# A change to a kernel

A Trainium2 kernel in raw Bass. Each change is traced through the code before it is run; then its result is given, and at the end why.

## The inputs

The reference program's inputs, by name, type and shape:

~~~text
x: float32 [8, 1024, 512]
condB_zX: float32 [8]
condB_zY: float32 [8]
condB_zR: float32 [8]
itok_B_0_2: int32 [8]
itok_B_0_7: int32 [8]
itok_B_0_6: int32 [8]
L1_cond_W1: float32 [512, 128]
L1_cond_b1: float32 [128]
L1_cond_v: float32 [128]
L2_cond_weight: float32 [8, 512, 512]
L2_cond_bias: float32 [8, 512]
L3_cond_down_w: float32 [8, 512, 128]
L3_cond_down_b: float32 [8, 128]
L3_cond_up_w: float32 [8, 128, 512]
L3_cond_up_b: float32 [8, 512]
L3_cond_ln_g: float32 [8, 512]
L3_cond_ln_b: float32 [8, 512]
~~~

## The kernel

This version passes the check below. Parts that the changes do not touch are left out, as marked.

~~~python
from contextlib import ExitStack
import numpy as np
import concourse.bass as bass
from concourse import mybir
F32 = mybir.dt.float32
F32R = mybir.dt.float32r
I32 = mybir.dt.int32
ALU = mybir.AluOpType
ACT = mybir.ActivationFunctionType
AX = mybir.AxisListType
P = 128
BIG = -1.0e30
EPS = 1e-5
TABLE = 7
Z_X, Z_Y, CENTRE, MINUS_R, IS_PREFIX, IS_POSTFIX, IS_CLOZE = range(7)
def wait_past(eng, sem, count):
    if isinstance(count, int) and count <= 0:
        return
    eng.wait_ge(sem, count)
class Chain:
    def __init__(self, sem, per_batch):
        self.sem, self.per_batch, self.n = sem, per_batch, 0
    def start(self):
        assert self.n in (0, self.per_batch)
        self.n = 0
    def mark(self, ins):
        ins.then_inc(self.sem, 1)
        self.n += 1
    def wait(self, eng, batch):
        eng.wait_ge(self.sem, batch * self.per_batch + self.n)
def build(nc, x, condB_zX, condB_zY, condB_zR, itok_B_0_2, itok_B_0_7, itok_B_0_6,
          L1_W1, L1_b1, L1_v, L2_w, L2_b, L3_dw, L3_db, L3_uw, L3_ub, L3_g, L3_b, out):
    B, S, D = x.shape
    A = L1_W1.shape[1]
    NJ = S // P
    KD = D // P
    NC = NJ // 2
    NSUB, NPROF = L2_w.shape[0], L3_dw.shape[0]
    assert A == P and NJ == 8 and KD == 4
    HALF = S // 2
    NB = NJ * NJ
    MASK = P + NB + NJ
    YB, XB, OB = 3, 2, 4
    with ExitStack() as ctx:
        def sb(name, shape, dt=F32):
            return ctx.enter_context(nc.sbuf_tensor(name, shape, dt))
        def ps(name, cols):
            return ctx.enter_context(nc.psum_tensor(name, [P, cols], F32))
        def sem(name):
            return ctx.enter_context(nc.semaphore(name))
# ... lines 51 to 76 left out
        for q in range(2):
            with nc.sbuf_tensor(f"x1t{q}", [P, KD, S], F32) as a:
                x1t.append(a)
            x2l.append(sb(f"x2l{q}", [P, KD, S], F32R))
            with nc.sbuf_tensor(f"x1{q}", [P, KD, NJ, P], F32) as a:
# ... lines 82 to 98 left out
        bias_all = sb("bias_all", [P, D])
# ... lines 100 to 115 left out
        NF = 5
        front_ps = ctx.enter_context(nc.psum_tensor("front_ps", [P, NF, 512], F32))
# ... lines 118 to 122 left out
        W_PARTS = ((0, 1), (2,), (3,))
        w_ps = (pair_b, cbank, pair_a[:, 0:D])
        SN, ZG = cbank[:, 0:NJ], cbank[:, NJ:2 * NJ]
        BZ = pair_a[:, 512:513]
        GROUPS = ((0, 3), (3, 6), (6, 8))
        GROUP_BANK = ((0, 1, 2), (3, 4, 2))
        GROUP_ORDER = (2, 0, 1)
        NG = len(GROUPS)
        off = [0]
        def cols(n):
            off[0] += n
            return small[:, off[0] - n:off[0]]
        MI = cols(NJ)
        MDIAG, MCAR, M, NEGM = cols(NJ), cols(NJ), cols(NJ), cols(NJ)
        KM = cols(NB)
        ARG = cols(2 * NJ + NB)
        EX = cols(2 * NJ + NB)
        E_ROW, KAP, ALH = EX[:, 0:NJ], EX[:, NJ:NJ + NB], EX[:, NJ + NB:]
        ZD, CC, ZT, RZ, AL = cols(NJ), cols((KD + 1) * NJ), cols(NJ), cols(NJ), cols(NJ)
# ... lines 142 to 147 left out
        beside_made = sem("beside_made")
        rows_summed = sem("rows_summed")
        rows_taken = sem("rows_taken")
        const_made = sem("const_made")
        table_made = sem("table_made")
        cur_ready = sem("cur_ready")
        wt_loaded = sem("wt_loaded")
        row_loaded = sem("row_loaded")
        up_loaded = sem("up_loaded")
        halo = sem("halo")
        c_done = sem("c_done")
        pool_a = sem("pool_a")
        scaled_rows = sem("scaled_rows")
        around = sem("around")
        own_done = sem("own_done")
        l0_done = sem("l0_done")
        xt_ps = sem("xt_ps")
        x1t_ready = sem("x1t_ready")
        h_ps = sem("h_ps")
        th_ready = sem("th_ready")
        sc_ps = sem("sc_ps")
        sn_ps = sem("sn_ps")
        sb_read = sem("sb_read")
        arg_ready = sem("arg_ready")
        ex_ready = sem("ex_ready")
        negm_ready = sem("negm_ready")
        p_exp = sem("p_exp")
        g_ps = sem("g_ps")
        cc_ready = sem("cc_ready")
        al_ready = sem("al_ready")
        pn_ready = sem("pn_ready")
        al_ps = sem("al_ps")
        pt_ps = sem("pt_ps")
        alb_ready = sem("alb_ready")
        pt_ready = sem("pt_ready")
        p_mm = sem("p_mm")
        x2s = sem("x2s")
        x2h_ready = sem("x2h_ready")
        x2l_ready = sem("x2l_ready")
        wn_ready = sem("wn_ready")
        v_ps = sem("v_ps")
        vh_ready = sem("vh_ready")
        vl_ready = sem("vl_ready")
        bz_ps = sem("bz_ps")
        bz_ready = sem("bz_ready")
        wt_ps = sem("wt_ps")
        wth_ready = sem("wth_ready")
        wtl_ready = sem("wtl_ready")
        wuh_ready = sem("wuh_ready")
        wul_ready = sem("wul_ready")
        bias_h = sem("bias_h")
        bias_ready = sem("bias_ready")
        g_loaded = sem("g_loaded")
        z_ps = sem("z_ps")
        zf_ready = sem("zf_ready")
        zl_ready = sem("zl_ready")
        y_ps = sem("y_ps")
        bias_ps = sem("bias_ps")
        bias_kept = sem("bias_kept")
        y_seeded = sem("y_seeded")
        x3_ready = sem("x3_ready")
        u_ps = sem("u_ps")
        y_free = sem("y_free")
        last_sum = sem("last_sum")
        last_stored = [sem(f"last_stored{i}") for i in range(OB)]
        mv_ready = sem("mv_ready")
        ve_ready = sem("ve_ready")
        rstd_ready = sem("rstd_ready")
        scaled = sem("scaled")
        dve_opening = sem("dve_opening")
        dve_front = sem("dve_front")
        dve_back = sem("dve_back")
        dve_setup = sem("dve_setup")
        pool_own = sem("pool_own")
        x_loaded = [sem(f"x_loaded{c}") for c in range(NC)]
        below_added = [sem(f"below_added{c}") for c in range(NC)]
        base_stored = [sem(f"base_stored{i}") for i in range(XB)]
        stored = [sem(f"stored{i}") for i in range(OB)]
        CREDIT = NJ
        LAST, FIRST_LAST = B - 1, 2
        SEEDED = (3, 4, 5, 6)
        CONST_DMAS, SCALAR_DMAS, CONST_MADE = 3, 4, 3
        X_DMAS = [5] + [2] * (NC - 1)
        BELOW_DMAS = [1] * (NC - 1) + [4]
        def before(t, ring):
            return t - ring if t >= ring else max(u for u in range(NJ) if u % ring == t % ring) - NJ
        def half(h):
            return slice(h * HALF, (h + 1) * HALF)
        def blk(j):
            return slice(j * P, (j + 1) * P)
        def run(eng, program):
            program(None, None, 0, 1)
            program(None, 0, 1, 0)
            for i in range(B - 2):
                program(i, i + 1, i + 2, 1 - i % 2)
            program(B - 2, B - 1, None, 1)
            program(B - 1, None, None, 0)
        block = ctx.enter_context(nc.Block())
        @block.sync
        def _(sp):
            def col(a):
                return a.rearrange("(p o) -> p o", o=1)
            def spread(a):
                return a.rearrange("(o b) -> o b", o=1).to_broadcast([P, B])
            def load_scalars():
                for q, z in enumerate((condB_zX, condB_zY, condB_zR)):
                    sp.dma_start(raw3[:, q, :], spread(z)).then_inc(scalars_in, 16)
                sp.dma_start(tok_i[:, :], spread(itok_B_0_2)).then_inc(scalars_in, 16)
            def load_first(c):
                r0 = c * 2 * P
                sp.dma_start(xn[:, c, :, 1:D + 1], x[0:1, r0:r0 + 2 * P, :].rearrange(
                    "b (j p) d -> p (b j) d", p=P)).then_inc(x_loaded[c], 16)
            def load_edges():
                first = x[0:1, :, :].rearrange("b p d -> (b p) d")
                for lo, hi, src in ((0, 1, first[1:2, :]), (1, NJ, first[P - 1:S - P:P, :]),
                                    (NJ, 2 * NJ - 1, first[P:S:P, :]), (2 * NJ - 1, 2 * NJ, first[S - 2:S - 1, :])):
                    sp.dma_start(edges[lo:hi, :], src).then_inc(edges_in, 16)
            def load_constants():
                sp.dma_start(w1[:, :, :], L1_W1.rearrange("(k p) a -> p k a", p=P)).then_inc(const_in, 16)
                sp.dma_start(b1_col[:, :], col(L1_b1)).then_inc(const_in, 16)
                sp.dma_start(v_col[:, :], col(L1_v)).then_inc(const_in, 16)
            def load_x(n, c):
                r0, size = c * 2 * P, 2 * P
                wait_past(sp, l0_done, NC * (n - 1) + c + 1)
                def get(dst, lo, hi):
                    src = x[bass.ds(n, 1), lo:hi, :]
                    if hi - lo == size:
                        src = src.rearrange("b (j p) d -> p (b j) d", p=P)
                    else:
                        src = src.rearrange("b p d -> p (b d)")
                    sp.dma_start(dst, src).then_inc(x_loaded[c], 16)
                if c == 0:
                    get(xu[1:113, c, 0, :], 0, 112)
                    get(xu[113:P, c, 0, :], 112, P - 1)
                    get(xu[0:1, c, 0, :], 1, 2)
                    get(xu[:, c, 1, :], P - 1, 2 * P - 1)
                else:
                    get(xu[:, c, :, :], r0 - 1, r0 - 1 + size)
                get(xn[:, c, :, 1:D + 1], r0, r0 + size)
            def token(tok, n, count):
                return sp.value_load(tok.rearrange("(o b) -> o b", o=1)[:, bass.ds(n, 1)],
                                     min_val=0, max_val=count - 1)
            def load_rows(n):
                subject = token(itok_B_0_7, n, NSUB)
                profile = token(itok_B_0_6, n, NPROF)
                wait_past(sp, bias_ready, n)
                sp.wait_ge(table_made, 1)
                for i, (a, token_value) in enumerate(((L3_ub, profile), (L3_b, profile), (L2_b, subject))):
                    for p in (i, P // 2 + i):
                        sp.dma_start(rows[p:p + 1, :], a[bass.ds(token_value, 1), :]).then_inc(row_loaded, 16)
                wait_past(sp, wul_ready, n)
                sp.dma_start(wu[:, :], L3_uw[bass.ds(profile, 1), :, :].rearrange("s p h -> p (s h)")
                             ).then_inc(up_loaded, 16)
            def load_linear(n):
                subject = token(itok_B_0_7, n, NSUB)
                profile = token(itok_B_0_6, n, NPROF)
                wait_past(sp, wt_ps, 3 * n)
                wait_past(sp, bz_ps, n)
                sp.dma_start(wn[:, :, :], L2_w[bass.ds(subject, 1), :, :].rearrange(
                    "s (k p) h -> p (s k) h", p=P)).then_inc(wt_loaded, 16)
                sp.dma_start(wd[:, :, :], L3_dw[bass.ds(profile, 1), :, :].rearrange(
# ... lines 309 to 314 left out
            def load_scale(n, q):
                profile = token(itok_B_0_6, n, NPROF)
                wait_past(sp, y_free, NJ * (n - 1) + CREDIT)
                sp.dma_start(g_row[:, q, :], L3_g[bass.ds(profile, 1), :].to_broadcast([P, D])
                             ).then_inc(g_loaded, 16)
            def load(n, q):
                load_rows(n)
                load_linear(n)
                load_scale(n, q)
                for c in range(NC):
                    load_x(n + 1, c)
# ... lines 326 to 347 left out
            def link(ins):
                own[0] += 1
                ins.then_inc(pool_own, 1)
                pool.wait_ge(pool_own, own[0])
# ... lines 352 to 385 left out
                def add(dst, lo, hi):
                    src = x[bass.ds(m, 1), lo:hi, :]
                    if hi - lo == size:
                        src = src.rearrange("b (j p) d -> p (b j) d", p=P)
                    else:
                        src = src.rearrange("b p d -> p (b d)")
                    pool.dma_start(dst, src, accum_op=ALU.add).then_inc(below_added[c], 16)
# ... lines 393 to 399 left out
            def left_and_right(m, c):
                pool.wait_ge(halo, NC * m + c + 1)
                wait_past(pool, l0_done, NC * m + c - 1)
                pool.tensor_tensor(xd[:, c % 2, :, :], xn[:, c, :, 0:D], xn[:, c, :, 2:D + 2],
                                   ALU.add).then_inc(pool_a, 1)
            def first_left_and_right(c):
                pool.wait_ge(halo, c + 1)
                wait_past(pool, scaled_rows, c - 1)
                pool.tensor_tensor(xd[:, c % 2, :, :], xn[:, c, :, 0:D], xn[:, c, :, 2:D + 2],
                                   ALU.add).then_inc(pool_a, 1)
            def bias_rest(n, q):
                pool.wait_ge(wul_ready, n + 1)
                pool.wait_ge(bias_h, n + 1)
                rest = bias[P // 2:P, q, :]
                pool.tensor_tensor(rest, rows[P // 2:P, :], rest.bitcast(F32),
                                   ALU.subtract).then_inc(bias_ready, 1)
                pool.wait_ge(bias_ready, n + 1)
            def root(b, t):
                r = t % OB
                pool.wait_ge(ve_ready, NJ * b + t + 1)
                pool.tensor_tensor(rstd[:, r:r + 1], ve[:, r:r + 1], minus_half[:, :],
                                   ALU.pow).then_inc(rstd_ready, 1)
            def finish(b, t):
                pool.wait_ge(scaled, NJ * b + t + 1)
                pool.wait_ge(base_stored[t % XB], 16 * (NJ // XB * b + t // XB) + 32)
                pool.dma_start(out[bass.ds(b, 1), blk(t), :].rearrange("b p d -> p (b d)"),
                               o_sb[:, t % OB, :], accum_op=ALU.add).then_inc(stored[t % OB], 16)
            def left_and_right_behind(m, c):
                pool.wait_ge(around, NC * (m - 1) + c)
                left_and_right(m, c)
            def rest_up(n, q):
                pool.wait_ge(wuh_ready, n + 1)
                pool.tensor_tensor(wul[:, q, :], wu[:, :], wuh[:, q, :].bitcast(F32),
                                   ALU.subtract).then_inc(wul_ready, 1)
            def rest_x2(n, q, k):
                pool.wait_ge(x2h_ready, KD * n + k + 1)
                pool.wait_ge(x2s, NG * (KD * n + k + 1))
                pool.tensor_tensor(x2l[q][:, k, :], x2f[:, k % 2, :], x2h[q][:, k, :].bitcast(F32),
                                   ALU.subtract).then_inc(x2l_ready, 1)
# ... lines 439 to 506 left out
            def open_slots():
                for slot in range(OB):
                    pool.dma_start(o_sb[0:1, slot, :], L3_g[0:1, :]).then_inc(stored[slot], 16)
# ... lines 510 to 512 left out
        def _(pe):
            mm = pe.matmul
            def split_product(dst, parts, first, last):
                for q, (lhs, rhs) in enumerate(parts):
                    ins = mm(dst, lhs, rhs, start=first and q == 0, stop=last and q == len(parts) - 1,
                             skip_group_check=True)
                return ins
            def transpose_x1(n, q, c):
                pe.wait_ge(l0_done, NC * n + c + 1)
                wait_past(pe, *((wtl_ready, 3 * n - 2), (wtl_ready, 3 * n), (x1t_ready, NC * n + 1),
                                (x1t_ready, NC * n + 2))[c])
                pair = (pair_b, pair_a)[c % 2]
                for k in range(KD):
                    for j in range(2):
                        ins = pe.transpose(pair[:, k * 2 * P + j * P:k * 2 * P + (j + 1) * P],
                                           x1[q][:, k, 2 * c + j, :], ident[:, :])
                ins.then_inc(xt_ps, 1)
            def sum_rows(t):
                pe.wait_ge(x_loaded[t // 2], 16)
                if t >= 4:
                    pe.wait_ge(rows_taken, (1, 2, 3, 5)[t - 4])
                mm(row_ps[t], beside, xn[:, t // 2, t % 2, 1:D + 1], start=True, stop=False, skip_group_check=True)
                if t == 0:
                    pe.wait_ge(ends_made, 1)
                    pe.wait_ge(edges_in, 64)
                mm(row_ps[t], ends[:, t, :], edges, start=False, stop=True, skip_group_check=True
                   ).then_inc(rows_summed, 1)
            def score_hidden(n, q, h):
                pe.wait_ge(x1t_ready, NC * n + 2 * h + 2)
                if h == 0:
                    wait_past(pe, x2s, KD * NG * n)
                    wait_past(pe, wtl_ready, 3 * n - 1)
                for k in range(KD):
                    ins = mm(hidden_ps[h], w1[:, k, :], x1t[q][:, k, half(h)],
                             start=k == 0, stop=k == KD - 1)
                ins.then_inc(h_ps, 1)
            def spread_scores(n, h):
                pe.wait_ge(th_ready, 2 * n + h + 1)
                pe.wait_ge(x1t_ready, NC * n + 3)
                mm(pair_b[:, half(h)], v_col[:, 0:1].to_broadcast([P, P]), th[:, half(h)], start=True, stop=True
                   ).then_inc(sc_ps, 1)
            def scores_by_row(n):
                pe.wait_ge(th_ready, 2 * n + 2)
                for j in range(NJ):
                    ins = mm(SN[:, j:j + 1], th[:, blk(j)], v_col[:, :], start=True, stop=True)
                ins.then_inc(sn_ps, 1)
            def down_through_w(n):
                pe.wait_ge(wn_ready, n + 1)
                pe.wait_ge(th_ready, 2 * n + 2)
                for hb in range(KD):
                    for ob in range(KD):
                        ins = mm(pair_a[:, blk(hb)], wn[:, ob, blk(hb)], wd[:, ob, :],
                                 start=ob == 0, stop=ob == KD - 1)
                ins.then_inc(v_ps, 1)
                for ob in range(KD):
                    ins = mm(BZ, wd[:, ob, :], b_col[:, ob:ob + 1], start=ob == 0, stop=ob == KD - 1)
                ins.then_inc(bz_ps, 1)
            def block_sums(n):
                pe.wait_ge(ex_ready, n + 1)
                mm(ZG, ones[:, :], E_ROW, start=True, stop=True).then_inc(g_ps, 1)
            def transpose_w(n, part):
                if part == 0:
                    pe.wait_ge(x2s, KD * NG * (n + 1))
                for hb in W_PARTS[part]:
                    if hb == 3:
                        pe.wait_ge(zf_ready, 4 * n + 4)
                    for ob in range(KD):
                        ins = pe.transpose(w_ps[part][:, (hb - W_PARTS[part][0]) * D + ob * P:
                                                      (hb - W_PARTS[part][0]) * D + (ob + 1) * P],
                                           wn[:, ob, blk(hb)], ident[:, :])
                ins.then_inc(wt_ps, 1)
            def transpose_p(n, h):
                pe.wait_ge(pn_ready, 2 * n + h + 1)
                pe.wait_ge(vl_ready, n + 1)
                pe.wait_ge(bz_ready, n + 1)
                for j in range(4 * h, 4 * h + 4):
                    ins = pe.transpose(pair_a[:, blk(j)], pn[:, blk(j)], ident[:, :])
                ins.then_inc(pt_ps, 1)
            def transpose_alpha(n):
                pe.wait_ge(al_ready, n + 1)
                pe.wait_ge(sb_read, 2 * n + 2)
                for j in range(NJ):
                    ins = pe.transpose(pair_b[:, blk(j)], AL[:, j:j + 1].to_broadcast([P, P]), ident[:, :])
                ins.then_inc(al_ps, 1)
            def pool_blocks(n, q, k, groups):
                for g in groups:
                    j0, j1 = GROUPS[g]
                    last = [NG * u + GROUP_ORDER.index(v) for u in range(k) for v in range(NG)
                            if GROUP_BANK[u % 2][v] == GROUP_BANK[k % 2][g]]
                    if last:
                        pe.wait_ge(x2s, KD * NG * n + max(last) + 1)
                    elif k == 0 and g < 2:
                        pe.wait_ge(pt_ready, 2 * n + g + 1)
                    else:
                        pe.wait_ge(alb_ready, n + 1)
                    for j in range(j0, j1):
                        o = (j - j0) * (P + 1)
                        ins = mm(front_ps[:, GROUP_BANK[k % 2][g], o:o + P + 1], x1[q][:, k, j, :],
                                 pt[:, j, :], start=True, stop=True)
                if g == NG - 1:
                    ins.then_inc(p_mm, 1)
            def adapter_down(n, q):
                pe.wait_ge(x2s, KD * NG * n + 3 * NG)
                pe.wait_ge(vl_ready, n + 1)
                for h, ks in ((0, (0, 1, 2)), (1, (0, 1, 2)), (0, (3,)), (1, (3,))):
                    for k in ks:
                        if h == 0:
                            pe.wait_ge(x2l_ready, KD * n + k + 1)
                        ins = split_product(pair_a[:, half(h)], (
                            (vh[:, k, :], x2h[q][:, k, half(h)]), (vl[:, k, :], x2h[q][:, k, half(h)]),
                            (vh[:, k, :], x2l[q][:, k, half(h)])), k == 0, k == KD - 1)
                    if k == KD - 1:
                        ins.then_inc(z_ps, 1)
            def linear(b, q, t):
                y = ys[t % YB]
                if t == 0:
                    pe.wait_ge(bias_ready, b + 1)
                if t < 2 or t == 7:
                    pe.wait_ge(y_free, NJ * b + before(t, YB) + 1 + CREDIT)
                    mm(y[:, :], rows_on[:, 0, :], bias[:, q, :], start=True, stop=False, skip_group_check=True)
                elif t == 2:
                    pe.wait_ge(bias_kept, b + 1)
                else:
                    pe.wait_ge(y_seeded, len(SEEDED) * b + SEEDED.index(t) + 1)
                for k in range(KD):
                    if t == 0 and k != 1:
                        pe.wait_ge(wtl_ready, 3 * b + (1, 1, 2, 3)[k])
                    ins = split_product(y[:, :], (
                        (x2h[q][:, k, blk(t)], wth[:, k, :]), (x2h[q][:, k, blk(t)], wtl[:, k, :]),
                        (x2l[q][:, k, blk(t)], wth[:, k, :])), False, k == KD - 1)
                ins.then_inc(y_ps, 1)
            def spread_bias(n, q):
                pe.wait_ge(bias_ready, n + 1)
                pe.wait_ge(y_free, NJ * n + before(2, YB) + 1 + CREDIT)
                mm(ys[2][:, :], rows_on[:, 0, :], bias[:, q, :], start=True, stop=False, skip_group_check=True
                   ).then_inc(bias_ps, 1)
            def adapter_up(b, q, t):
                y = ys[t % YB]
                pe.wait_ge(x3_ready, NJ * b + t + 1)
                if t == 0:
                    pe.wait_ge(wul_ready, b + 1)
                if t % (NJ // 2) == 0:
                    pe.wait_ge(zl_ready, 2 * b + t // (NJ // 2) + 1)
                mm(y[:, :], rows_on[:, 1, :], bias[:, q, :], start=False, stop=False, skip_group_check=True)
                ins = split_product(y[:, :], (
                    (zh[:, blk(t)], wuh[:, q, :]), (zh[:, blk(t)], wul[:, q, :]),
                    (zl[:, blk(t)], wuh[:, q, :])), False, True)
                ins.then_inc(u_ps, 1)
            def program(b, n, m, q):
                if n is None and m is None:
                    adapter_up(b, 1 - q, 3)
                    linear(b, 1 - q, 4)
                    linear(b, 1 - q, 5)
                    adapter_up(b, 1 - q, 4)
                    linear(b, 1 - q, 6)
                    adapter_up(b, 1 - q, 5)
                    adapter_up(b, 1 - q, 6)
                    linear(b, 1 - q, 7)
                    adapter_up(b, 1 - q, 7)
                    return
                if n is None and b is None:
                    pe.wait_ge(dve_setup, 1)
                    for _ in range(3):
                        mm(cbank, rows[:, 0:P], rows[:, :], start=True, stop=True)
                    pe.wait_ge(beside_made, 1)
                    for t in range(6):
                        sum_rows(t)
                    pe.wait_ge(const_made, 1)
                    transpose_x1(m, 1 - q, 0)
                    sum_rows(6)
                    transpose_x1(m, 1 - q, 1)
                    sum_rows(7)
                    transpose_x1(m, 1 - q, 2)
                    pe.wait_ge(const_in, 16 * CONST_DMAS)
                    pe.wait_ge(rows_taken, 4)
                    score_hidden(m, 1 - q, 0)
                    transpose_x1(m, 1 - q, 3)
                    score_hidden(m, 1 - q, 1)
                    spread_scores(m, 0)
                    spread_scores(m, 1)
                    scores_by_row(m)
                    down_through_w(m)
                    pe.wait_ge(const_made, CONST_MADE)
                    block_sums(m)
                    transpose_p(m, 0)
                    return
                if n is not None:
                    transpose_alpha(n)
                    transpose_p(n, 1)
                if b is not None:
                    adapter_up(b, 1 - q, 3)
                if n is not None:
                    pool_blocks(n, q, 0, (0,))
                    pool_blocks(n, q, 0, (1,))
                    pool_blocks(n, q, 0, (2,))
                if b is not None:
                    linear(b, 1 - q, 4)
                if n is not None:
                    pool_blocks(n, q, 1, (0, 1))
                    pool_blocks(n, q, 1, (2,))
                    pool_blocks(n, q, 2, (0, 1))
                if b is not None:
                    adapter_up(b, 1 - q, 4)
                if n is not None:
                    pool_blocks(n, q, 2, (2,))
                if b is not None:
                    linear(b, 1 - q, 5)
                if n is not None:
                    pool_blocks(n, q, 3, (0, 1))
                    pool_blocks(n, q, 3, (2,))
                if b is not None:
                    linear(b, 1 - q, 6)
                    adapter_up(b, 1 - q, 5)
                    linear(b, 1 - q, 7)
                    adapter_up(b, 1 - q, 6)
                if n is not None:
                    transpose_w(n, 0)
                    transpose_w(n, 1)
                    adapter_down(n, q)
                if b is not None:
                    adapter_up(b, 1 - q, 7)
                if m is not None:
                    transpose_x1(m, 1 - q, 0)
                if n is not None:
                    spread_bias(n, q)
                    transpose_w(n, 2)
                    linear(n, q, 0)
                if m is not None:
                    transpose_x1(m, 1 - q, 1)
                if n is not None:
                    linear(n, q, 1)
                if m is not None:
                    score_hidden(m, 1 - q, 0)
                    transpose_x1(m, 1 - q, 2)
                    transpose_x1(m, 1 - q, 3)
                if n is not None:
                    adapter_up(n, q, 0)
                if m is not None:
                    score_hidden(m, 1 - q, 1)
                if n is not None:
                    adapter_up(n, q, 1)
                if m is not None:
                    spread_scores(m, 0)
                    spread_scores(m, 1)
                    scores_by_row(m)
                    down_through_w(m)
                    block_sums(m)
                if n is not None:
                    linear(n, q, 2)
                    linear(n, q, 3)
                    adapter_up(n, q, 2)
                if m is not None:
                    transpose_p(m, 0)
            run(pe, program)
        @block.scalar
        def _(act):
            def copy(dst, src):
                return act.activation(dst, src, ACT.Identity)
            def reflect(m, c):
                act.wait_ge(x_loaded[c], 16 * X_DMAS[c] * m + 16)
                copy(xn[:, c, :, 0:D + 2:D + 1], xn[:, c, :, 2:D:D - 3]).then_inc(halo, 1)
            def scale_rows(m, c):
                act.wait_ge(cur_ready, m + 1)
                act.wait_ge(below_added[c], 16 * BELOW_DMAS[c] * m)
                act.activation(xu[:, c, :, :], xu[:, c, :, :], ACT.Identity,
                               scale=cur[:, Z_Y:Z_Y + 1]).then_inc(scaled_rows, 1)
            def scale_sides(c):
                act.wait_ge(pool_a, c + 1)
                act.activation(xu[:, c, :, :], xd[:, c % 2, :, :], ACT.Identity,
                               scale=cur[:, Z_X:Z_X + 1]).then_inc(scaled_rows, 1)
            def first_centre(c):
                act.wait_ge(cur_ready, 1)
                wait_past(act, l0_done, c - 1)
                act.activation(own0[:, c % 2, :, :], xn[:, c, :, 1:D + 1], ACT.Identity,
                               bias=cur[:, CENTRE:CENTRE + 1], scale=cur[:, MINUS_R:MINUS_R + 1]
                               ).then_inc(c_done, 1)
            def centre(m, c):
                act.wait_ge(around, NC * (m - 1) + c + 1)
                act.activation(xd[:, c % 2, :, :], xn[:, c, :, 1:D + 1], ACT.Identity,
                               bias=cur[:, CENTRE:CENTRE + 1], scale=cur[:, MINUS_R:MINUS_R + 1]
                               ).then_inc(c_done, 1)
            def keep_x1t(n, q, c):
                act.wait_ge(xt_ps, NC * n + c + 1)
                wait_past(act, y_ps, NJ * (n - 2) + 2 * c + 2)
                pair = (pair_b, pair_a)[c % 2]
                copy(x1t[q][:, :, c * 2 * P:(c + 1) * 2 * P],
                     pair[:, :].rearrange("p (k q) -> p k q", k=KD)).then_inc(x1t_ready, 1)
            def hidden(n, h):
                wait_past(act, p_mm, KD * n)
                act.wait_ge(h_ps, 2 * n + h + 1)
                act.activation(th[:, half(h)], hidden_ps[h], ACT.Tanh,
                               bias=b1_col[:, 0:1]).then_inc(th_ready, 1)
            def small_exps(n):
                act.wait_ge(arg_ready, n + 1)
                wait_past(act, g_ps, n)
                act.activation(EX, ARG, ACT.Exp).then_inc(ex_ready, 1)
            def row_exps(n):
                act.wait_ge(negm_ready, n + 1)
                for j in range(NJ):
                    ins = act.activation(pn[:, blk(j)], pn[:, blk(j)], ACT.Exp, bias=NEGM[:, j:j + 1],
                                         accum_out=ZD[:, j:j + 1])
                ins.then_inc(p_exp, 1)
            def round_v(n):
                act.wait_ge(v_ps, n + 1)
                wait_past(act, z_ps, 2 * n)
                copy(vh[:, :, :], pair_a[:, 0:KD * P].rearrange("p (k q) -> p k q", k=KD)
                     ).then_inc(vh_ready, 1)
            def round_w(n, part):
                lo, hi = W_PARTS[part][0], W_PARTS[part][-1] + 1
                act.wait_ge(wt_ps, 3 * n + part + 1)
                wait_past(act, y_ps, NJ * n)
                copy(wth[:, lo:hi, :], w_ps[part].rearrange("p (k q) -> p k q", k=hi - lo)
                     ).then_inc(wth_ready, 1)
            def round_up(n, q):
                act.wait_ge(up_loaded, 16 * n + 16)
                wait_past(act, y_free, NJ * (n - 1) + CREDIT)
                copy(wuh[:, q, :], wu[:, :]).then_inc(wuh_ready, 1)
            def round_bias(n, q):
                act.wait_ge(row_loaded, 96 * n + 96)
                wait_past(act, y_free, NJ * (n - 1) + CREDIT)
                copy(bias[:, q, :], rows[:, :]).then_inc(bias_h, 1)
            def keep_p(n, h):
                act.wait_ge(pt_ps, 2 * n + h + 1)
                if h == 0:
                    copy(pt[:, :, P], E_ROW)
                copy(pt[:, 4 * h:4 * h + 4, 0:P], pair_a[:, half(h)].rearrange("p (j l) -> p j l", l=P)
                     ).then_inc(pt_ready, 1)
            def keep_alpha(n):
                act.wait_ge(al_ps, n + 1)
                wait_past(act, x2s, KD * NG * n)
                copy(alb[:, :], pair_b[:, :]).then_inc(alb_ready, 1)
            def round_x2(n, q, k):
                act.wait_ge(x2s, NG * (KD * n + k + 1))
                copy(x2h[q][:, k, :], x2f[:, k % 2, :]).then_inc(x2h_ready, 1)
            def adapter_relu(n, h):
                act.wait_ge(bz_ready, n + 1)
                act.wait_ge(z_ps, 2 * n + h + 1)
                wait_past(act, u_ps, NJ * n - NJ // 2 + h * (NJ // 2))
                act.activation(zf[:, half(h)], pair_a[:, half(h)], ACT.Relu,
                               bias=bz[:, 0:1]).then_inc(zf_ready, 1)
                act.activation(zh[:, half(h)], pair_a[:, half(h)], ACT.Relu,
                               bias=bz[:, 0:1]).then_inc(zf_ready, 1)
            def keep_bias(n):
                act.wait_ge(bias_ps, n + 1)
                copy(bias_all[:, :], ys[2][:, :]).then_inc(bias_kept, 1)
            def seed(b, t):
                act.wait_ge(y_free, NJ * b + before(t, YB) + 1 + CREDIT)
                copy(ys[t % YB][:, :], bias_all[:, :]).then_inc(y_seeded, 1)
            def keep_x3(b, t):
                act.wait_ge(y_ps, NJ * b + t + 1)
                act.wait_ge(base_stored[t % XB], 16 * (NJ // XB * b + t // XB) + 16)
                copy(x3[:, t % XB, :], ys[t % YB][:, :]).then_inc(x3_ready, 1)
            def scale(b, t):
                o = o_sb[:, t % OB, :]
                act.wait_ge(rstd_ready, NJ * b + t + 1)
                act.wait_ge(y_free, NJ * b + t + 1 + CREDIT)
                act.activation(o, o, ACT.Identity, scale=rstd[:, t % OB:t % OB + 1]).then_inc(scaled, 1)
            def store_base(b, t):
                act.wait_ge(x3_ready, NJ * b + t + 1)
                act.dma_start(out[bass.ds(b, 1), blk(t), :].rearrange("b p d -> p (b d)"),
                              x3[:, t % XB, :]).then_inc(base_stored[t % XB], 16)
            def keep_last_x3(t):
                act.wait_ge(y_ps, NJ * LAST + t + 1)
                if t - XB >= FIRST_LAST:
                    act.wait_ge(last_sum, t - XB - FIRST_LAST + 1)
                else:
                    act.wait_ge(base_stored[t % XB], 16 * (NJ // XB * LAST + t // XB) + 16)
                copy(x3[:, t % XB, :], ys[t % YB][:, :]).then_inc(x3_ready, 1)
            def store_last(t):
                act.wait_ge(last_sum, t - FIRST_LAST + 1)
                act.dma_start(out[LAST:LAST + 1, blk(t), :].rearrange("b p d -> p (b d)"),
                              o_sb[:, t % OB, :]).then_inc(last_stored[t % OB], 16)
            def program(b, n, m, q):
                if n is None and m is None:
                    keep_last_x3(2)
                    seed(b, 4)
                    keep_last_x3(3)
                    scale(b, 1)
                    seed(b, 5)
                    keep_last_x3(4)
                    seed(b, 6)
                    store_last(2)
                    for t in range(5, NJ):
                        keep_last_x3(t)
                        store_last(t - 2)
                    store_last(NJ - 2)
                    store_last(NJ - 1)
                    return
                if n is None and b is None:
                    reflect(m, 0)
                    first_centre(0)
                    reflect(m, 1)
                    scale_sides(0)
                    first_centre(1)
                    reflect(m, 2)
                    scale_sides(1)
                    reflect(m, 3)
                    first_centre(2)
                    scale_sides(2)
                    keep_x1t(m, 1 - q, 0)
                    scale_sides(3)
                    first_centre(3)
                    keep_x1t(m, 1 - q, 1)
                    keep_x1t(m, 1 - q, 2)
                    hidden(m, 0)
                    keep_x1t(m, 1 - q, 3)
                    round_up(m, 1 - q)
                    hidden(m, 1)
                    round_bias(m, 1 - q)
                    return
                if n is not None:
                    small_exps(n)
                    row_exps(n)
                    round_v(n)
                if b is not None:
                    keep_x3(b, 2)
                    store_base(b, 2)
                    keep_x3(b, 3)
                    store_base(b, 3)
                    seed(b, 4)
                    scale(b, 1)
                if m is not None:
                    reflect(m, 0)
                    reflect(m, 1)
                    reflect(m, 2)
                    reflect(m, 3)
                if n is not None:
                    keep_p(n, 0)
                    keep_p(n, 1)
                    keep_alpha(n)
                if m is not None:
                    scale_rows(m, 0)
                    centre(m, 0)
                if b is not None:
                    keep_x3(b, 4)
                    store_base(b, 4)
                    seed(b, 5)
                if n is not None:
                    round_x2(n, q, 0)
                if b is not None:
                    scale(b, 2)
                if n is not None:
                    round_x2(n, q, 1)
                if m is not None:
                    scale_rows(m, 1)
                if b is not None:
                    seed(b, 6)
                    scale(b, 3)
                    keep_x3(b, 5)
                    store_base(b, 5)
                if n is not None:
                    round_x2(n, q, 2)
                if b is not None:
                    scale(b, 4)
                    keep_x3(b, 6)
                    store_base(b, 6)
                if n is not None:
                    round_x2(n, q, 3)
                if b is not None:
                    keep_x3(b, 7)
                    store_base(b, 7)
                if n is not None:
                    round_w(n, 0)
                    round_w(n, 1)
                if m is not None:
                    scale_rows(m, 2)
                    centre(m, 1)
                if n is not None:
                    adapter_relu(n, 0)
                    adapter_relu(n, 1)
                if m is not None:
                    keep_x1t(m, 1 - q, 0)
                if n is not None:
                    round_w(n, 2)
                if b is not None:
                    scale(b, 5)
                if m is not None:
                    scale_rows(m, 3)
                    centre(m, 2)
                    keep_x1t(m, 1 - q, 1)
                    centre(m, 3)
                if b is not None:
                    scale(b, 6)
                if n is not None:
                    keep_bias(n)
                    keep_x3(n, 0)
                    store_base(n, 0)
                if b is not None:
                    scale(b, 7)
                if n is not None:
                    keep_x3(n, 1)
                    store_base(n, 1)
                if m is not None:
                    hidden(m, 0)
                    keep_x1t(m, 1 - q, 2)
                    keep_x1t(m, 1 - q, 3)
                    round_up(m, 1 - q)
                    hidden(m, 1)
                if n is not None:
                    scale(n, 0)
                    seed(n, 3)
                if m is not None:
                    round_bias(m, 1 - q)
            run(act, program)
            for q in range(OB):
                direct = len([t for t in range(FIRST_LAST, NJ) if t % OB == q])
                act.wait_ge(stored[q], 16 * (B * NJ // OB - direct) + 16)
                act.wait_ge(last_stored[q], 16 * direct)
        @block.vector
        def _(dve):
            opening = Chain(dve_opening, 3)
            front = Chain(dve_front, 21)
            back = Chain(dve_back, NJ)
            def by_j(a):
                return a.rearrange("p (a b) -> p a b", b=NJ)
            def make_table():
                made = [0]
                def link(ins):
                    made[0] += 1
                    ins.then_inc(dve_setup, 1)
                    dve.wait_ge(dve_setup, made[0])
                link(dve.memset(rows[:, :], 0.0))
                link(dve.memset(rows_on_f[:, :, :], 0.0))
                for lo in (0, P // 2):
                    link(dve.memset(rows_on_f[lo:lo + 3, 0, :], 1.0))
                    link(dve.memset(rows_on_f[lo:lo + 1, 0, :], 0.0))
                    link(dve.memset(rows_on_f[lo:lo + 2, 1, :], -1.0))
                    link(dve.memset(rows_on_f[lo:lo + 1, 1, :], 1.0))
                link(dve.tensor_copy(rows_on[:, :, :], rows_on_f[:, :, :]))
                dve.wait_ge(strip_made, 1)
                dve.tensor_tensor(beside, strip[:, 0:P], strip[:, 2:P + 2],
                                  ALU.add).then_inc(beside_made, 1)
                dve.wait_ge(scalars_in, 16 * SCALAR_DMAS)
                zx, zy, zr = (raw3[:, q, :] for q in range(3))
                link(dve.tensor_copy(tok_f[:, :], tok_i[:, :]))
                link(dve.tensor_copy(table[:, Z_X:Z_Y + 1, :], raw3[:, 0:2, :]))
                link(dve.tensor_scalar(table[:, MINUS_R, :], zr, -1.0, None, ALU.mult))
                link(dve.tensor_scalar(table[:, IS_PREFIX, :], tok_f[:, :], 0.0, None, ALU.is_equal))
                link(dve.tensor_scalar(table[:, IS_POSTFIX, :], tok_f[:, :], 1.0, None, ALU.is_equal))
                centre, cloze = table[:, CENTRE, :], table[:, IS_CLOZE, :]
                link(dve.tensor_scalar(centre, zx, -2.0, 1.0, ALU.mult, ALU.add))
                link(dve.scalar_tensor_tensor(out=centre, in0=zy, scalar=-2.0, in1=centre,
                                              op0=ALU.mult, op1=ALU.add))
                link(dve.tensor_tensor(centre, centre, zr, ALU.add))
                link(dve.tensor_scalar(cloze, table[:, IS_PREFIX, :], -1.0, 1.0, ALU.mult, ALU.add))
                dve.tensor_tensor(cloze, cloze, table[:, IS_POSTFIX, :], ALU.subtract).then_inc(table_made, 1)
                dve.wait_ge(table_made, 1)
            def take_scalars(n):
                opening.start()
                wait_past(dve, c_done, NC * n)
                dve.tensor_copy(cur[:, :], table[:, :, bass.ds(n, 1)].rearrange("p a b -> p (a b)")
                                ).then_inc(cur_ready, 1)
                dve.wait_ge(cur_ready, n + 1)
            def take_mask(n):
                opening.mark(dve.tensor_scalar(mask[:, :], masks[:, 2, :], cur[:, IS_CLOZE:IS_CLOZE + 1],
                                             None, ALU.mult))
                for kind, col in ((1, IS_POSTFIX), (0, IS_PREFIX)):
                    opening.wait(dve, n)
                    opening.mark(dve.scalar_tensor_tensor(
                        out=mask[:, :], in0=masks[:, kind, :], scalar=cur[:, col:col + 1],
                        in1=mask[:, :], op0=ALU.mult, op1=ALU.add))
            def add_around(m, c):
                dve.wait_ge(scaled_rows, NC * m + c + 1)
                dve.wait_ge(pool_a, NC * m + c + 1)
                dve.scalar_tensor_tensor(out=xu[:, c, :, :], in0=xd[:, c % 2, :, :], scalar=cur[:, Z_X:Z_X + 1],
                                         in1=xu[:, c, :, :], op0=ALU.mult, op1=ALU.add
                                         ).then_inc(around, 1)
            def add_rows(c):
                dve.wait_ge(scaled_rows, c + 1)
                for j in range(2):
                    dve.wait_ge(rows_summed, 2 * c + j + 1)
                    ins = dve.scalar_tensor_tensor(out=xu[:, c, j, :], in0=row_ps[2 * c + j],
                                                   scalar=cur[:, Z_Y:Z_Y + 1], in1=xu[:, c, j, :],
                                                   op0=ALU.mult, op1=ALU.add)
                    ins.then_inc(rows_taken, 1)
                dve.wait_ge(rows_taken, 2 * c + 2)
            def first_times_x(c):
                dve.wait_ge(c_done, c + 1)
                dve.tensor_tensor(own0[:, c % 2, :, :], own0[:, c % 2, :, :], xn[:, c, :, 1:D + 1],
                                  ALU.mult).then_inc(own_done, 1)
            def first_diffuse(q, c):
                dve.wait_ge(own_done, c + 1)
                dve.tensor_tensor(x1[q][:, :, 2 * c:2 * c + 2, :].rearrange("p k j i -> p j k i"),
                                  own0[:, c % 2, :, :].rearrange("p j (k i) -> p j k i", i=P),
                                  xu[:, c, :, :].rearrange("p j (k i) -> p j k i", i=P),
                                  ALU.add).then_inc(l0_done, 1)
            def times_x(m, c):
                dve.wait_ge(c_done, NC * m + c + 1)
                dve.tensor_tensor(xd[:, c % 2, :, :], xd[:, c % 2, :, :], xn[:, c, :, 1:D + 1],
                                  ALU.mult).then_inc(own_done, 1)
            def diffuse(m, q, c):
                dve.wait_ge(own_done, NC * m + c + 1)
                wait_past(dve, y_ps, NJ * (m - 2) + 2 * c + 2)
                dve.tensor_tensor(x1[q][:, :, 2 * c:2 * c + 2, :].rearrange("p k j i -> p j k i"),
                                  xd[:, c % 2, :, :].rearrange("p j (k i) -> p j k i", i=P),
                                  xu[:, c, :, :].rearrange("p j (k i) -> p j k i", i=P),
                                  ALU.add).then_inc(l0_done, 1)
            def add_identity(n):
                dve.wait_ge(wt_loaded, 64 * n + 64)
                diagonal = wn[:, :, :].rearrange("p k h -> p (k h)")
                for k in range(KD):
                    d = diagonal[:, k * (D + P):k * (D + P) + P]
                    ins = dve.tensor_tensor(d, d, ident[:, :], ALU.add)
                ins.then_inc(wn_ready, 1)
# ... lines 1117 to 1147 left out
            def rest_v(n):
                dve.wait_ge(vh_ready, n + 1)
                dve.tensor_tensor(vl[:, :, :], pair_a[:, 0:KD * P].rearrange("p (k q) -> p k q", k=KD),
                                  vh[:, :, :].bitcast(F32), ALU.subtract).then_inc(vl_ready, 1)
            def block_weights(n):
                dve.wait_ge(g_ps, n + 1)
                dve.wait_ge(ex_ready, n + 1)
                front.mark(dve.tensor_tensor(prod[:, 0, :, :], ZG.rearrange("p (o i) -> p o i", o=1
                                             ).to_broadcast([P, NJ, NJ]), by_j(KAP), ALU.mult))
                front.wait(dve, n)
                dve.tensor_reduce(CC[:, 0:NJ], prod[:, 0, :, :], AX.X, ALU.add).then_inc(cc_ready, 1)
# ... lines 1159 to 1171 left out
            def probabilities(n, h):
                for j in range(4 * h, 4 * h + 4):
                    ins = dve.scalar_tensor_tensor(out=pn[:, blk(j)], in0=pn[:, blk(j)],
                                                   scalar=RZ[:, j:j + 1], in1=ident[:, :],
                                                   op0=ALU.mult, op1=ALU.add)
                ins.then_inc(pn_ready, 1)
            def adapter_bias(n):
                dve.wait_ge(bz_ps, n + 1)
                wait_past(dve, zf_ready, 4 * n)
                dve.tensor_tensor(bz[:, :], BZ, bd_col[:, :], ALU.add).then_inc(bz_ready, 1)
            def rest_w(n, part):
                lo, hi = W_PARTS[part][0], W_PARTS[part][-1] + 1
                dve.wait_ge(wth_ready, 3 * n + part + 1)
                dve.tensor_tensor(wtl[:, lo:hi, :], w_ps[part].rearrange("p (k q) -> p k q", k=hi - lo),
                                  wth[:, lo:hi, :].bitcast(F32), ALU.subtract).then_inc(wtl_ready, 1)
            def carry_products(n, k):
                dve.wait_ge(p_mm, KD * n + k + 1)
                for g, (j0, j1) in enumerate(GROUPS):
                    sums = front_ps[:, GROUP_BANK[k % 2][g], 0:(j1 - j0) * (P + 1)].rearrange(
                        "p (o i c) -> p o i c", o=1, c=P + 1)[:, :, :, P]
                    ins = dve.tensor_tensor(prod[:, k % 2, :, j0:j1], sums.to_broadcast([P, NJ, j1 - j0]),
                                            by_j(KAP)[:, :, j0:j1], ALU.mult)
                front.mark(ins)
            def carry(k):
                return CC[:, (k + 1) * NJ:(k + 2) * NJ]
            def carry_sums(n, k):
                front.wait(dve, n)
                front.mark(dve.tensor_reduce(carry(k), prod[:, k % 2, :, :], AX.X, ALU.add))
# ... lines 1200 to 1214 left out
            def rest_z(n, h):
                dve.wait_ge(zf_ready, 4 * n + 2 * h + 2)
                dve.tensor_tensor(zl[:, half(h)], zf[:, half(h)], zh[:, half(h)].bitcast(F32),
                                  ALU.subtract).then_inc(zl_ready, 1)
# ... lines 1219 to 1233 left out
            def subtract_mean(b, q, t):
                dve.wait_ge(g_loaded, 16 * b + 16)
                dve.scalar_tensor_tensor(out=o_sb[:, t % OB, :], in0=ys[t % YB][:, :],
                                         scalar=mv[:, t % OB, 0:1], in1=g_row[:, q, :],
                                         op0=ALU.subtract, op1=ALU.mult).then_inc(y_free, 1)
            def sum_last(t):
                dve.wait_ge(rstd_ready, NJ * LAST + t + 1)
                dve.wait_ge(x3_ready, NJ * LAST + t + 1)
                dve.wait_ge(y_free, NJ * LAST + t + 1 + CREDIT)
                o = o_sb[:, t % OB, :]
                dve.scalar_tensor_tensor(out=o, in0=o, scalar=rstd[:, t % OB:t % OB + 1], in1=x3[:, t % XB, :],
                                         op0=ALU.mult, op1=ALU.add).then_inc(last_sum, 1)
# ... lines 1246 to 1372 left out
_INS = ["x", "condB_zX", "condB_zY", "condB_zR", "itok_B_0_2", "itok_B_0_7", "itok_B_0_6",
        "L1_cond_W1", "L1_cond_b1", "L1_cond_v", "L2_cond_weight", "L2_cond_bias", "L3_cond_down_w",
        "L3_cond_down_b", "L3_cond_up_w", "L3_cond_up_b", "L3_cond_ln_g", "L3_cond_ln_b"]
def kernel(**inputs):
# ... lines 1377 to 1380 left out
    for name in _INS:
        a = np.ascontiguousarray(inputs[name])
        arrays[f"in_{name}"] = a
        args.append(nc.dram_tensor(f"in_{name}", a.shape, mybir.dt.from_np(a.dtype),
                                   kind="ExternalInput").ap())
    out = nc.dram_tensor("out_0", inputs["x"].shape, F32, kind="ExternalOutput").ap()
# ... lines 1387 to 1389 left out
~~~

## The check

Each version is built for the chip and then run in the instruction-level simulator with its race detector on. The run must end, and the outputs must be finite and agree with the reference within bounds. A version can fail by a data race, a semaphore race, a deadlock, NaN or inf, wrong values, a read of memory that it has not written, or a refusal by the build. The simulator fills memory that was never written with NaN and refuses most reads of bytes that still belong to an earlier tile. The race detector takes semaphore waits and drains, with what follows from them, as order. Queue order serves between TensorE's matmuls and transposes, except in the row-tile case below; on another engine it does not order a compute instruction's write after an earlier compute instruction's read, whatever the distance. It also counts as data races, when nothing orders them, two engines on one PSUM bank and 32-partition quadrant, reads included; two matmuls from different row tiles of one tiling mode into one bank and quadrant; and two Pool instructions in which different Q7 cores both read or both write the same 16 partitions, the cores being counted from each operand's start partition. A wait on an engine's compute instruction covers its earlier compute instructions. Most reads of SBUF or PSUM bytes last written under another tensor's name are refused, padding included.

## Change 1, to the kernel above

~~~diff
--- before.py
+++ after.py
@@ -225,7 +225,7 @@
         stored = [sem(f"stored{i}") for i in range(OB)]
         CREDIT = NJ
         LAST, FIRST_LAST = B - 1, 2
-        SEEDED = (3, 4, 5, 6)
+        SEEDED = (1, 3, 4, 5, 6, 7)
         CONST_DMAS, SCALAR_DMAS, CONST_MADE = 3, 4, 3
         X_DMAS = [5] + [2] * (NC - 1)
         BELOW_DMAS = [1] * (NC - 1) + [4]
@@ -627,7 +627,7 @@
                 y = ys[t % YB]
                 if t == 0:
                     pe.wait_ge(bias_ready, b + 1)
-                if t < 2 or t == 7:
+                if t == 0:
                     pe.wait_ge(y_free, NJ * b + before(t, YB) + 1 + CREDIT)
                     mm(y[:, :], rows_on[:, 0, :], bias[:, q, :], start=True, stop=False, skip_group_check=True)
                 elif t == 2:
@@ -747,11 +747,9 @@
                     transpose_x1(m, 1 - q, 3)
                 if n is not None:
                     adapter_up(n, q, 0)
+                    adapter_up(n, q, 1)
                 if m is not None:
                     score_hidden(m, 1 - q, 1)
-                if n is not None:
-                    adapter_up(n, q, 1)
-                if m is not None:
                     spread_scores(m, 0)
                     spread_scores(m, 1)
                     scores_by_row(m)
@@ -892,7 +890,10 @@
                     keep_last_x3(4)
                     seed(b, 6)
                     store_last(2)
-                    for t in range(5, NJ):
+                    keep_last_x3(5)
+                    seed(b, 7)
+                    store_last(3)
+                    for t in range(6, NJ):
                         keep_last_x3(t)
                         store_last(t - 2)
                     store_last(NJ - 2)
@@ -964,6 +965,7 @@
                     round_x2(n, q, 2)
                 if b is not None:
                     scale(b, 4)
+                    seed(b, 7)
                     keep_x3(b, 6)
                     store_base(b, 6)
                 if n is not None:
@@ -984,17 +986,19 @@
                     keep_x1t(m, 1 - q, 0)
                 if n is not None:
                     round_w(n, 2)
-                if b is not None:
-                    scale(b, 5)
+                    keep_bias(n)
                 if m is not None:
                     scale_rows(m, 3)
+                if n is not None:
+                    seed(n, 1)
+                if m is not None:
                     centre(m, 2)
                     keep_x1t(m, 1 - q, 1)
                     centre(m, 3)
                 if b is not None:
+                    scale(b, 5)
                     scale(b, 6)
                 if n is not None:
-                    keep_bias(n)
                     keep_x3(n, 0)
                     store_base(n, 0)
                 if b is not None:
~~~

### Trace

1. Hunks in order.
   - `SEEDED` grows from four tiles to six. This changes `y_seeded` counts per batch.
   - `linear`: only t=0 keeps the bias matmul with `start=True`. Tiles 1 and 7 (both `ys[1]`) now wait on `y_seeded`.
   - PE program: `adapter_up(n, q, 1)` moves ahead of `score_hidden(m, 1 - q, 1)`.
   - ACT last pass: `seed(b, 7)` goes between `keep_last_x3(5)` and `store_last(3)`.
   - ACT steady pass: `seed(b, 7)` follows `scale(b, 4)`.
   - ACT steady pass: `keep_bias(n)` moves up behind `round_w(n, 2)`, `seed(n, 1)` is added after `scale_rows(m, 3)`, and `scale(b, 5)` moves behind `centre(m, 3)`. Touched: `bias_all`, `ys[1]`, `ys[2]`, `bias_kept`, `y_seeded`, `scaled`.

2. Do the `y_seeded` counts match issue order? ACT seeds tile 1 and tile 3 in batch n's own pass, then 4, 5, 6, 7 in the next pass, before `seed(n+1, 1)`. `linear` waits for `6*b + index + 1`: batch 0 gives 1 to 6, batch 1 starts at 7, and batch B-1 ends at 6B. All increments come from ACT in that order, so the counts agree.

3. Is `ys[1]` free at each seed? For t=7, `before(7, 3)` is 4, so the wait is `y_free >= 8b + 13`, which is tile 4. In the steady pass `scale(b, 4)` just before already waits for that value. For t=1, `before(1, 3)` is 7 - 8 = -1, so the wait is `y_free >= 8n + 8`, tile 7 of the previous batch; for n=0 it is the credit of 8. Both are the values that the removed `linear` waits used, so bank reuse closes, `seed(0, 1)` aside, whose count is only the credit.

4. Are the written-bits of `ys[1]` set in batch 0? No matmul with `start=True` is left for `ys[1]` under that name. By the Trainium skill's PSUM page, a later matmul adds to engine-written data only where the bit is set. `row_ps[t]` receives `start=True` matmuls, and the reuse waits `(1, 2, 3, 5)` suggest shared banks, but the definitions of `row_ps` and `ys` are left out. This remains unsettled. From batch 1 on, earlier matmuls have set the bits.

5. Does the PE move block? `adapter_up(n, 1)` needs `x3_ready` from `keep_x3(n, 1)`, which ACT issues before `hidden(m, 0)`. That copy needs `linear(n, 1)`, earlier on PE. `score_hidden(m, 1)` still waits for `x1t_ready` 4m+4. No cycle in these lines.

6. Can ACT stall at the new `seed(n, 1)` or the later `scale(b, 5)`? Now `centre(m, 2)` sits behind `y_free` of (b, 7), and `scale(b, 5)` behind `around` for c=3. If DVE issues `times_x(m, 2)` before `subtract_mean(b, 7)`, or Pool issues `finish(b, 5)` before `left_and_right(m, 3)`, a cycle arises. Those program bodies are left out, so this stays open. The first pass has b None, so neither arises there.

7. Is `bias_all` overwritten safely? `seed(b, 7)` reads it; `keep_bias(n)` later writes it. PE's `linear(b, 7)` waits on that seed's `y_seeded`, then issues `spread_bias(n)`, whose `bias_ps` ACT awaits in `keep_bias`. This write after read is ordered by `act.wait_ge(bias_ps, n + 1)`.

8. Is the new read after write of `bias_all` ordered? `keep_bias(n)` does `copy(bias_all[:, :], ys[2][:, :]).then_inc(bias_kept, 1)`. `seed(n, 1)` does `copy(ys[t % YB][:, :], bias_all[:, :])` after only `y_free >= 8n + 8`. That count is met by DVE's work on the previous batch, or by credit, and nothing in it follows `keep_bias(n)`. `bias_kept` is awaited by PE alone, in `linear` t=2, later.
   Before the change the first reader was `seed(n, 3)`, waiting for `y_free` of (n, 0). That follows PE's wait on `x3_ready` of `keep_x3(n, 0)`, issued after `keep_bias`, so the old path covered the write.

9. Does the neighbour between them help? With m present, `scale_rows(m, 3)` waits on `cur_ready` and `below_added`, neither following `keep_bias(n)`. In `program(B - 2, B - 1, None, 1)` m is None, so copy and seed are adjacent on ACT. The Trainium skill's VectorE page reports stale same-engine reads without a semaphore, including a ScalarE accumulator output used as the next op's scale; it says that AWS's compiler likewise treats a same-engine read-after-write as needing a semaphore. Queue order therefore gives no ordering here.

10. Weighing. The unsynchronised ACT write and read of `bias_all` appears on every schedule, already in the first pass for n=0 and adjacently for n=B-1. The possible cycle of step 6 comes later and rests on unseen lines, as does the written-bit doubt of step 4. The forecast is a data race on `bias_all` between `keep_bias(n)` and `seed(n, 1)`.

Verdict before the run: it fails with a data race (chance of passing: 17 in 100).

### Result

The version failed with a data race.

~~~text
RaceCondition: Single-core race (core 0)
READ(bias_all) without proper synchronization with prior op WRITE(bias_all) which is Activation instruction #56, but this READ is only synchronized with Activation instructions through #53.
Prior Instruction I-4819 : ACT Activation wait:S[bias_ps]>=1 out=[dt.float32@bias_all_set:[[512, 128], [1, 512]]] in=[dt.float32@y2_set:[[512, 128], [1, 512]], 0, 1, 0] func=ActivationFunctionType.Identity  update:S[bias_kept]++1
Current Instruction I-4824 : ACT Activation wait:S[y_free]>=8 out=[dt.float32@y1_set:[[512, 128], [1, 512]]] in=[dt.float32@bias_all_set:[[512, 128], [1, 512]], 0, 1, 0] func=ActivationFunctionType.Identity  update:S[y_seeded]++1
~~~

## Trying a fix

Step 8 found this fault: I-4819 is `keep_bias(0)`, Activation #56, writing `bias_all`; I-4824 is `seed(0, 1)`, synchronised only through #53. Its `y_free` wait of 8 is the credit. The added `seed(n, 1)` lacks a `bias_kept` wait; placed in `seed`, it covers every tile.

~~~diff
--- before.py
+++ after.py
@@ -855,4 +855,5 @@
                 copy(bias_all[:, :], ys[2][:, :]).then_inc(bias_kept, 1)
             def seed(b, t):
+                act.wait_ge(bias_kept, b + 1)
                 act.wait_ge(y_free, NJ * b + before(t, YB) + 1 + CREDIT)
                 copy(ys[t % YB][:, :], bias_all[:, :]).then_inc(y_seeded, 1)
~~~

Only `keep_bias` raises `bias_kept`, once per batch and ahead of every seed of that batch on ACT, so count b + 1 orders write before read and cannot block by itself. The next increment follows these waits. What remains is older than the patch: possible cycles around the later `scale(b, 5)` through left-out DVE and Pool orders, and the first written-bits of `ys[1]`. These lower the odds but do not outweigh the closed race. Chance of passing: 72 in 100.

The patched version passed the check.

The run confirms that the race on `bias_all` is gone and that no second fault showed in the simulator; the patched version was not run on a chip. The wait cures the fault, with no part of the change given up. Only `seed(n, 1)` is shown to need it; for the later tiles of a batch it is redundant, since ACT has already passed the same count at `seed(n, 1)`. The possible cycles and the written-bits doubt, which rested on left-out lines, caused no failure.

## Why change 1 failed

The deciding rule comes from the check and the message: queue order on ACT does not order this read after the write; a semaphore wait or an explicit drain must.

In the passing kernel the first reader, `seed(n, 3)`, was covered by its `y_free` wait, likely through `x3_ready` of `keep_x3(n, 0)`.

On a chip (not run) the harm is unclear. The Trainium skill's VectorE page measures stale same-engine reads on VectorE and for a ScalarE accumulator output used as `scale`; the read here is a plain ScalarE copy of a whole tile.

The trace in hindsight. Step 8 decided it, and step 9 closed the queue-order escape; both hold.

Steps 4 and 6 rested on left-out definitions and programs. The patched version keeps both arrangements, so in the simulator the written-bits of `ys[1]` and the later `scale(b, 5)` caused no failure. The cycles of step 6 would block whatever the timing, so a run that ended rules them out; the pass alone does not settle the written-bits on a chip. Step 8's account of the old protection also leans on left-out lines, since the printed `subtract_mean` shows no wait tied to `adapter_up`.

To carry over. When a new reader of a buffer is put earlier on the engine that writes it, check that a semaphore wait or a drain orders it after that write, because the previous first reader may have been ordered only through a chain of waits that the new reader does not have.
